# Causal mask of the attention scores moved from mask matmuls on the tensor engine to a fused pass with the row maximum on the vector engine

A Trainium2 kernel in raw Bass, reviewed for correctness before it was run.

## The reference

~~~python
import numpy as np
import jax
import jax.numpy as jnp
def _softmax(x, axis=-1):
    return jax.nn.softmax(x, axis=axis)
def _gelu(x):
    return jax.nn.gelu(x, approximate=True)
def _silu(x):
    return jax.nn.silu(x)
def _sigmoid(x):
    return jax.nn.sigmoid(x)
def _layernorm(x, axis=-1, eps=1e-05):
    m = jnp.mean(x, axis=axis, keepdims=True)
    v = jnp.var(x, axis=axis, keepdims=True)
    return (x - m) / jnp.sqrt(v + eps)
def _scatter_add(tgt, idx, src, axis=0):
    return tgt.at[idx].add(src)
def _segment_sum(src, seg, n):
    return jax.ops.segment_sum(src, seg, n)
kernel_name = 'mk_prb_d1_jaxref_r8_0a79ff'
def setup_inputs(seed: int=0):
    np.random.seed(seed)
    _w = jnp.asarray
    def _L0_attn_setup():
        import jax, jax.numpy as jnp
        import numpy as np
        D_MODEL = 128
        N_HEADS = 16
        D_HEAD = 64
        LAMBDA_INIT = 0.8
        key = jax.random.key(seed)
        ks = jax.random.split(key, 6)
        B, S = (2, 256)
        std = 0.02
        x = jax.random.normal(ks[0], (B, S, D_MODEL), dtype=jnp.float32)
        Wq = jax.random.normal(ks[1], (D_MODEL, 2 * N_HEADS * D_HEAD), dtype=jnp.float32) * std
        Wk = jax.random.normal(ks[2], (D_MODEL, 2 * N_HEADS * D_HEAD), dtype=jnp.float32) * std
        Wv = jax.random.normal(ks[3], (D_MODEL, 2 * N_HEADS * D_HEAD), dtype=jnp.float32) * std
        Wo = jax.random.normal(ks[4], (N_HEADS * D_HEAD, D_MODEL), dtype=jnp.float32) * std
        lq1 = jnp.zeros((D_HEAD,), dtype=jnp.float32)
        lk1 = jnp.zeros((D_HEAD,), dtype=jnp.float32)
        lq2 = jnp.zeros((D_HEAD,), dtype=jnp.float32)
        lk2 = jnp.zeros((D_HEAD,), dtype=jnp.float32)
        return {'x': x, 'Wq': Wq, 'Wk': Wk, 'Wv': Wv, 'Wo': Wo, 'lq1': lq1, 'lk1': lk1, 'lq2': lq2, 'lk2': lk2}
    _L0_attn_in = _L0_attn_setup()
    def _L0_ffn_setup():
        import jax, jax.numpy as jnp
        import numpy as np
        T, Z, D_DIM = (8, 256, 128)
        N_EXP, P_SLOT, H = (64, 32, 128)
        LN_EPS = 1e-05
        key = jax.random.key(seed)
        k = jax.random.split(key, 5)
        s = 0.02
        return {'x': jax.random.normal(k[0], (T, Z, D_DIM), dtype=jnp.float32), 'phi_w': jax.random.normal(k[1], (N_EXP * P_SLOT, D_DIM), dtype=jnp.float32) * s, 'phi_b': jax.random.normal(k[2], (N_EXP * P_SLOT,), dtype=jnp.float32) * s, 'expert_w': jax.random.normal(k[3], (N_EXP, D_DIM, H), dtype=jnp.float32) * s, 'expert_b': jax.random.normal(k[4], (N_EXP, H), dtype=jnp.float32) * s}
    _L0_ffn_in = _L0_ffn_setup()
    _d = {'L0_attn_x': _L0_attn_in['x'], 'L0_attn_Wq': _L0_attn_in['Wq'], 'L0_attn_Wk': _L0_attn_in['Wk'], 'L0_attn_Wv': _L0_attn_in['Wv'], 'L0_attn_Wo': _L0_attn_in['Wo'], 'L0_attn_lq1': _L0_attn_in['lq1'], 'L0_attn_lk1': _L0_attn_in['lk1'], 'L0_attn_lq2': _L0_attn_in['lq2'], 'L0_attn_lk2': _L0_attn_in['lk2'], 'L0_ffn_phi_w': _L0_ffn_in['phi_w'], 'L0_ffn_phi_b': _L0_ffn_in['phi_b'], 'L0_ffn_expert_w': _L0_ffn_in['expert_w'], 'L0_ffn_expert_b': _L0_ffn_in['expert_b']}
    _x0 = _d['L0_attn_x']
    _d['L0_attn_x'] = jax.random.normal(jax.random.fold_in(jax.random.key(seed), 1), (16, 256, 128), dtype=_x0.dtype)
    del _x0
    return _d
def reference(L0_attn_x, L0_attn_Wq, L0_attn_Wk, L0_attn_Wv, L0_attn_Wo, L0_attn_lq1, L0_attn_lk1, L0_attn_lq2, L0_attn_lk2, L0_ffn_phi_w, L0_ffn_phi_b, L0_ffn_expert_w, L0_ffn_expert_b):
    def _L0_attn_ref(x, Wq, Wk, Wv, Wo, lq1, lk1, lq2, lk2):
        import jax, jax.numpy as jnp
        import numpy as np
        D_MODEL = 128
        N_HEADS = 16
        D_HEAD = 64
        LAMBDA_INIT = 0.8
        B, S, D = x.shape
        h, dh = (N_HEADS, D_HEAD)
        q = (x @ Wq).reshape(B, S, 2, h, dh)
        k = (x @ Wk).reshape(B, S, 2, h, dh)
        v = (x @ Wv).reshape(B, S, 2, h, dh)
        q1, q2 = (q[:, :, 0], q[:, :, 1])
        k1, k2 = (k[:, :, 0], k[:, :, 1])
        v1, v2 = (v[:, :, 0], v[:, :, 1])
        scale = 1.0 / jnp.sqrt(jnp.asarray(dh, dtype=x.dtype))
        lam = jnp.exp(jnp.dot(lq1, lk1)) - jnp.exp(jnp.dot(lq2, lk2)) + LAMBDA_INIT
        causal = jnp.tril(jnp.ones((S, S), dtype=bool))
        neg_inf = jnp.asarray(-1e+30, dtype=x.dtype)
        s1 = jnp.einsum('bshd,bthd->bhst', q1, k1) * scale
        s2 = jnp.einsum('bshd,bthd->bhst', q2, k2) * scale
        s1 = jnp.where(causal, s1, neg_inf)
        s2 = jnp.where(causal, s2, neg_inf)
        a1 = jax.nn.softmax(s1, axis=-1)
        a2 = jax.nn.softmax(s2, axis=-1)
        o = jnp.einsum('bhst,bthd->bshd', a1, v1) - lam * jnp.einsum('bhst,bthd->bshd', a2, v2)
        o = o.reshape(B, S, h * dh) * (1.0 - LAMBDA_INIT)
        return o @ Wo
    def _L0_ffn_ref(x, phi_w, phi_b, expert_w, expert_b):
        import jax, jax.numpy as jnp
        import numpy as np
        T, Z, D_DIM = (8, 256, 128)
        N_EXP, P_SLOT, H = (64, 32, 128)
        LN_EPS = 1e-05
        t, z, d = x.shape
        n = expert_w.shape[0]
        p = phi_w.shape[0] // n
        logits = (jnp.einsum('tzd,ed->tze', x, phi_w) + phi_b).reshape(t, z, n, p)
        D = jax.nn.softmax(logits, axis=3)
        C = jax.nn.softmax(logits, axis=2)
        X_tilde = jnp.einsum('tznp,tzd->npd', D, x)
        X_tilde = jnp.clip(X_tilde, -33000.0, 65000.0)
        mu = jnp.mean(X_tilde, axis=-1, keepdims=True)
        var = jnp.mean(jnp.square(X_tilde - mu), axis=-1, keepdims=True)
        X_tilde = (X_tilde - mu) * jax.lax.rsqrt(var + LN_EPS)
        X_tilde = jnp.tanh(X_tilde)
        Y_tilde = jnp.einsum('npd,ndH->npH', X_tilde, expert_w) + expert_b[:, None, :]
        Y = jnp.einsum('tznp,npH->tzH', C, Y_tilde)
        return Y
    x = L0_attn_x
    xn = _layernorm(x, axis=-1)
    x = x + _L0_attn_ref(xn, L0_attn_Wq, L0_attn_Wk, L0_attn_Wv, L0_attn_Wo, L0_attn_lq1, L0_attn_lk1, L0_attn_lq2, L0_attn_lk2) + _L0_ffn_ref(xn, L0_ffn_phi_w, L0_ffn_phi_b, L0_ffn_expert_w, L0_ffn_expert_b)
    return x
_drawn_inputs = setup_inputs
def setup_inputs(seed=0):
    import zlib
    import numpy as np
    out = dict(_drawn_inputs(seed))
    spreads = {'L0_attn_lq1': (0.0, 2.0),
     'L0_attn_lk1': (0.0, 2.0),
     'L0_attn_lq2': (0.0, 0.8),
     'L0_attn_lk2': (0.0, 0.8)}
    factors = {'L0_attn_Wq': 8.0,
     'L0_attn_Wk': 8.0,
     'L0_attn_Wv': 8.0,
     'L0_attn_Wo': 8.0,
     'L0_ffn_phi_b': 64.0,
     'L0_ffn_phi_w': 8.0,
     'L0_ffn_expert_w': 8.0,
     'L0_ffn_expert_b': 55.394}
    for name, (base, spread) in spreads.items():
        noise = np.random.default_rng([zlib.crc32(name.encode()), seed]).standard_normal(out[name].shape)
        drawn = base * np.exp(spread * noise) if base else spread * noise
        out[name] = jnp.asarray(drawn.astype(out[name].dtype))
    for name, factor in factors.items():
        out[name] = (out[name] * factor).astype(out[name].dtype)
    return out
~~~

## The kernel before

This version passed the check below.

Parts that the change does not touch are left out, as marked.

~~~python
from contextlib import ExitStack
import numpy as np
import concourse.bass as bass
from concourse import mybir
from concourse.alu_op_type import AluOpType as ALU
F32 = mybir.dt.float32
F32R = mybir.dt.float32r
BF16 = mybir.dt.bfloat16
ACT = mybir.ActivationFunctionType
AX = mybir.AxisListType
P = 128
NB, S, D = 16, 256, 128
NT = NB * S
NTT = NT // P
DH = 64
NH = 16
NHH = 2 * NH
G = 4
NG = NHH // G
GV = G * DH
NPAIR = NB // 2
PT = 2 * S
NU = NG * NPAIR
NV = 2 * NU
NE, NP_, NS_ = 64, 32, 2048
NST = NS_ // P
BK = 512
EB = BK // NP_
LAMBDA_INIT = 0.8
OUT_SCALE = 1.0 - LAMBDA_INIT
SCORE_SCALE = DH ** -0.5
EPS = 1e-5
MASKED = -1e30
ITER = NTT
EW = NE // 8
def wait(eng, sem, value):
    if value > 0:
        eng.wait_ge(sem, value)
def live(i, n):
    return 0 <= i < n
def f32(ap):
    return ap.bitcast(F32)
def product3(pe, out, w_hi, w_lo, m_hi, m_lo, start=True, stop=True):
    pe.matmul(out, w_hi, m_hi, start=start, stop=False, skip_group_check=True)
    pe.matmul(out, w_hi, m_lo, start=False, stop=False, skip_group_check=True)
    return pe.matmul(out, w_lo, m_hi, start=False, stop=stop, skip_group_check=True)
def group_view(w, g):
    return w.rearrange("p (s k r e d) -> k e p s r d", s=2, r=2, e=2, d=DH)[g // 2, g % 2]
def load_projections(eng, env, g):
    raw = env["a_raw"][:].rearrange("p (n s r d) -> p n s r d", n=2, s=2, r=2)
    for n, name in enumerate(("wq", "wk")):
        eng.dma_start(raw[:, n], group_view(env[name], g)).then_inc(env["a_raw_in"], 16)
def load_values(eng, env, g):
    eng.dma_start(env["v_raw"][:].rearrange("p (s r d) -> p s r d", s=2, r=2),
                  group_view(env["wv"], g)).then_inc(env["v_raw_in"], 16)
# ... lines 56 to 59 left out
def value_halves(env):
    for n, scale in enumerate((OUT_SCALE, env["neg_lam"][:])):
        cols = slice(n * P, (n + 1) * P)
        yield scale, env["v_raw"][:, cols], [w[:, cols] for w in env["v_w"]]
def projections_high(nc, act, env, g):
    act.wait_ge(env["a_raw_in"], 32 * (g + 1))
# ... lines 66 to 70 left out
def values_high(nc, act, env, g):
    act.wait_ge(env["v_raw_in"], 16 * (g + 1))
    for scale, src, dst in value_halves(env):
        nc.scalar.activation(dst[0], src, ACT.Identity, scale=scale).then_inc(env["v_hi"], 1)
def values_low(nc, dve, env, g):
    for n, (scale, src, dst) in enumerate(value_halves(env)):
        dve.wait_ge(env["v_hi"], 2 * g + n + 1)
        nc.vector.scalar_tensor_tensor(out=dst[1], in0=src, scalar=scale, in1=f32(dst[0]), op0=ALU.mult,
                                       op1=ALU.subtract).then_inc(env["v_lo"], 1)
def output_high(nc, act, env, g):
# ... lines 81 to 86 left out
def setup_phase(nc, env):
    NBANK = 6
    with ExitStack() as ctx:
        def sb(name, shape, dt=F32):
            return ctx.enter_context(nc.sbuf_tensor(name, shape, dt))
        def sem(name):
            return ctx.enter_context(nc.semaphore(name))
# ... lines 94 to 106 left out
        ps = ctx.enter_context(nc.psum_tensor("ps_setup", [P, NBANK, BK], F32))
        x_loaded = [sem(f"x_loaded{c}") for c in range(4)]
        loaded = {n: sem("loaded_" + n) for n in ("phi", "l")}
        s_const = sem("s_const")
        job_done = sem("job_done")
        hi_out = sem("hi_out")
# ... lines 113 to 117 left out
        lam_exp = sem("lam_exp")
        ident, identb, mask = env["ident"], env["identb"], env["mask"]
        xT, phiT, x_sb, neg_lam = env["xT"], env["phiT"], env["xn"], env["neg_lam"]
        x_tiles = env["x"].rearrange("(t p) d -> p t d", p=P)
        QT = NTT // 4
        N_DVE = 5
        jobs = [("phi", i) for i in range(4)] + [("x", i) for i in range(8)]
        def parts(kind, i):
            return [t[:, i * BK:(i + 1) * BK] for t in (phiT if kind == "phi" else xT)]
        block = ctx.enter_context(nc.Block())
        @block.sync
        def _(sp):
            for c in (0, 2):
                sp.dma_start(x_sb[:, c * QT:(c + 1) * QT, :], x_tiles[:, c * QT:(c + 1) * QT, :]
                             ).then_inc(x_loaded[c], 16)
            for i, v in enumerate(("lq1", "lk1", "lq2", "lk2")):
                sp.dma_start(lqk[:, i, :], env[v].partition_broadcast(P)).then_inc(loaded["l"], 16)
            sp.dma_start(phi_w[:], env["phi_w"].rearrange("(t p) d -> p t d", p=P)).then_inc(loaded["phi"], 16)
            load_output(sp, env, 0)
            sp.dma_start(env["bias"][:], env["phi_b"].partition_broadcast(P)).then_inc(env["bias_in"], 16)
            for q in range(2):
                sp.wait_ge(hi_out, 4 + q + 1)
                sp.wait_ge(lo_out, 4 + q + 1)
                for h in range(2):
                    sp.dma_start(f32(env["xs"][q][h][:]), f32(xT[h][:, q * PT:(q + 1) * PT])
                                 ).then_inc(env["xs_in"][q], 16)
                if q == 0:
                    for h in range(2):
                        sp.dma_start(f32(env["fx"][h][:]), f32(xT[h][:, 0:P])).then_inc(env["fx_in"], 16)
        @block.gpsimd
        def _(pool):
            for t in (ident, identb):
                nc.gpsimd.memset(t[:], 0.0).then_inc(s_const, 1)
            nc.gpsimd.memset(mask[:], 0.0).then_inc(s_const, 1)
            pool.wait_ge(s_const, 3)
            for t in (ident, identb):
                nc.gpsimd.affine_select(out=t[:], in_=t[:], compare_op=ALU.not_equal, fill=1.0, base=0,
                                        pattern=[[-1, P]], channel_multiplier=1).then_inc(s_const, 1)
            nc.gpsimd.affine_select(out=mask[:], in_=mask[:], compare_op=ALU.is_ge, fill=MASKED, base=0,
                                    pattern=[[0, G], [-1, P]], channel_multiplier=1).then_inc(s_const, 1)
            nc.gpsimd.memset(env["o_acc"][:], 0.0)
            nc.gpsimd.memset(env["xt_acc"][:], 0.0)
        @block.scalar
        def _(act):
            for c in (1, 3):
                act.dma_start(x_sb[:, c * QT:(c + 1) * QT, :], x_tiles[:, c * QT:(c + 1) * QT, :]
                              ).then_inc(x_loaded[c], 16)
            load_projections(act, env, 0)
            load_values(act, env, 0)
            def take_hi(n):
                act.wait_ge(job_done, n + 1)
                nc.scalar.activation(parts(*jobs[n])[0], ps[:, n % NBANK, :], ACT.Copy).then_inc(hi_out, 1)
            act.wait_ge(ln_step, 1)
            nc.scalar.activation(root[:], var[:], ACT.Sqrt).then_inc(var_root, 1)
            act.wait_ge(lam_step, 2)
            nc.scalar.activation(lexp[:], ldot[:], ACT.Exp).then_inc(lam_exp, 1)
            for n in range(4):
                take_hi(n)
            projections_high(nc, act, env, 0)
            act.wait_ge(ln_step, 7)
            for t in range(4 * N_DVE, NTT):
                ins = nc.scalar.activation(x_sb[:, t, :], x_sb[:, t, :], ACT.Identity, bias=shift[:, t:t + 1],
                                           scale=rstd[:, t:t + 1])
                if t % 4 == 3:
                    ins.then_inc(xn_act, 1)
            for n in range(4, len(jobs)):
                take_hi(n)
# ... lines 185 to 188 left out
        def _(dve):
# ... lines 190 to 198 left out
            dve.drain()
            nc.vector.tensor_scalar(var[:], mv[:, :, 1], EPS, None, ALU.add).then_inc(ln_step, 1)
            dve.wait_ge(loaded["l"], 64)
            nc.vector.tensor_tensor(lprod[:], lqk[:, 0:4:2, :], lqk[:, 1:4:2, :], ALU.mult).then_inc(lam_step, 1)
            dve.wait_ge(lam_step, 1)
            nc.vector.tensor_reduce(ldot[:], lprod[:], AX.X, ALU.add).then_inc(lam_step, 1)
            dve.wait_ge(var_root, 1)
            nc.vector.reciprocal(quot[:], root[:]).then_inc(ln_step, 1)
            dve.wait_ge(ln_step, 2)
            nc.vector.tensor_tensor(quot[:], quot[:], var[:], ALU.mult).then_inc(ln_step, 1)
            dve.wait_ge(ln_step, 3)
            nc.vector.tensor_tensor(quot[:], quot[:], root[:], ALU.add).then_inc(ln_step, 1)
            dve.wait_ge(ln_step, 4)
            nc.vector.tensor_scalar(quot[:], quot[:], 0.5, None, ALU.mult).then_inc(ln_step, 1)
# ... lines 213 to 217 left out
            for t in range(4 * N_DVE):
                ins = nc.vector.tensor_scalar(x_sb[:, t, :], x_sb[:, t, :], mv[:, t, 0:1], rstd[:, t:t + 1],
                                              ALU.subtract, ALU.mult)
                if t % 4 == 3:
                    ins.then_inc(xn_dve, 1)
            def take_lo(n):
                hi, lo = parts(*jobs[n])
# ... lines 225 to 231 left out
            dve.wait_ge(lam_step, 3)
            nc.vector.tensor_scalar(neg_lam[:], lam[:], LAMBDA_INIT, -OUT_SCALE, ALU.add, ALU.mult).then_inc(lam_step, 1)
            for n in range(4, len(jobs)):
                take_lo(n)
# ... lines 236 to 238 left out
        def _(pe):
            pe.wait_ge(s_const, 6)
            for n, (kind, i) in enumerate(jobs):
                if n >= NBANK:
                    pe.wait_ge(hi_out, n - NBANK + 1)
# ... lines 244 to 255 left out
def main_phase(nc, env):
    with ExitStack() as ctx:
        def sb(name, shape, dt=F32):
            return ctx.enter_context(nc.sbuf_tensor(name, shape, dt))
        def psum(name, banks):
            return ctx.enter_context(nc.psum_tensor(name, [P, banks, BK], F32))
        def sem(name):
            return ctx.enter_context(nc.semaphore(name))
# ... lines 264 to 301 left out
        NQ = NST // 4
        NDVE = NST // 2
        LAST = NTT - 1
        BANKS = (dict(v0=0, v1=1, wo=0, lg=1, xt=0),
# ... lines 306 to 309 left out
        SB = (1, 2, 0)
# ... lines 311 to 325 left out
        PER = NPAIR // 2
# ... lines 327 to 396 left out
        def _(pe):
            last_use = {}
            def take_bank(b, by, count):
                if b in last_use:
                    wait(pe, *last_use[b])
                last_use[b] = (by, count)
                return ps_tu[:, b, :]
            def transposes(v, q, k):
                if k == 0:
                    pe.wait_ge(norm_done, v + 1)
                n = 3 * v + k
                bank = ps_t[:, (q + k) % 2, :]
                wait(pe, t_out, n - 1)
                for i in range(4):
                    if k == 2:
                        src = e1[q][:, slot_of(i), P:S]
                    elif i % 2 == 0:
                        src = e0[q][:, 2 * k + i // 2, :]
                    else:
                        src = e1[q][:, slot_of(2 * k + i // 2), 0:P]
                    mm = pe.transpose(bank[:, i * P:(i + 1) * P], src, ident[:])
                mm.then_inc(t_mm, 1)
            def scores(v, j, unit):
                b, q = j % 2, (j // 2) % 2
                if b == 0:
                    pe.wait_ge(qk_dve, 2 * (unit + 1))
                    pe.wait_ge(qk_act, 2 * (unit + 1))
                for n, k in enumerate(SB):
                    wait(pe, exp_done, 3 * (v - 1) + n + 1)
                    heads = G if k == 0 else 2
                    masked = ps_s[:, k, :].rearrange("p (h t) -> p h t", h=heads)
                    if k > 0:
                        masked = masked[:, :, P:S]
                    pe.matmul(masked, identb[:], mask[:, 0:heads, :], start=True, stop=False, skip_group_check=True)
                def head(i, tile):
                    rows, c0 = slice((i % 2) * DH, (i % 2 + 1) * DH), b * S
                    queries = qk[q][rows, i // 2, c0 + tile * P:c0 + (tile + 1) * P]
                    keys = qk[q][rows, 2 + i // 2, c0:c0 + (tile + 1) * P]
                    if tile == 0:
                        out = ps_s[:, 0, i * P:(i + 1) * P]
                    else:
                        out = ps_s[:, 1 + i % 2, (i // 2) * S:(i // 2 + 1) * S]
                    return pe.matmul(out, queries, keys, start=False, stop=True, skip_group_check=True)
                head(0, 1)
                head(1, 0)
                head(3, 0).then_inc(odd_half, 1)
                head(2, 1).then_inc(s_mm[1], 1)
                head(1, 1)
                head(3, 1).then_inc(s_mm[2], 1)
                pe.wait_ge(odd_half, v + 1)
                head(0, 0)
                head(2, 0).then_inc(s_mm[0], 1)
            def logits(t, j):
                pe.wait_ge(fx_in, 32 * (t + 1))
                out = take_bank(BANKS[j]["lg"], lg_out, 4 * t + j + 1)
                product3(pe, out, fx[0][:], fx[1][:], phiT[0][:, j * BK:(j + 1) * BK],
                         phiT[1][:, j * BK:(j + 1) * BK]).then_inc(lg_mm, 1)
            def dispatch(t, j):
                if j == 0:
                    pe.wait_ge(fxn_in, 16 * (t + 1))
                pe.wait_ge(d_norm, 4 * t + j + 1)
                out = take_bank(xt_bank(t, j), xt_out, 4 * t + j + 1)
                pe.matmul(out, fxn[:], bank_of(disp, t, j), start=True, stop=True).then_inc(xt_mm, 1)
            def output(v, j, unit):
                b, q = j % 2, (j // 2) % 2
                if b == 0:
                    pe.wait_ge(v_out, 2 * (unit + 1))
                    wait(pe, o_lo, unit)
                pe.wait_ge(t_out, 3 * (v + 1))
                for part in range(3):
                    for i in range(G) if part == 2 else (2 * part, 2 * part + 1):
                        rows, cols = slice((i % 2) * DH, (i % 2 + 1) * DH), slice(i * DH, (i + 1) * DH)
                        if part < 2:
                            mm = pe.matmul(ps_o[rows, 0, b * S:(b + 1) * S], v_sb[q][:, 2 * b, cols],
                                           pT[:, part, (i % 2) * S:(i % 2 + 1) * S],
                                           start=(b == 0 and part == 0), stop=False, skip_group_check=True)
                        else:
                            mm = pe.matmul(ps_o[rows, 0, b * S + P:(b + 1) * S], v_sb[q][:, 2 * b + 1, cols],
                                           pT[:, 2, i * P:(i + 1) * P], start=False, stop=(i >= G - 2),
                                           skip_group_check=True)
                mm.then_inc(av_mm, 1)
            def project(unit, q, g, i, b):
                if i == 0:
                    pe.wait_ge(env["a_hi"], g + 1)
                    pe.wait_ge(env["a_lo"], g + 1)
                    pe.wait_ge(xs_in[q], 32 * (unit // 2 + 1))
                out = take_bank(b, qk_dve if i < 2 else qk_act, 2 * unit + i % 2 + 1)
                product3(pe, out, a_w[0][:, i * P:(i + 1) * P], a_w[1][:, i * P:(i + 1) * P],
                         xs[q][0][:], xs[q][1][:]).then_inc(qk_mm, 1)
# ... lines 486 to 501 left out
            def step(it, j, g, kk):
# ... lines 503 to 508 left out
                if j % 2 == 1:
                    def qk_part(i):
                        if live(unit + 1, NU):
                            project(unit + 1, (j // 2 + 1) % 2, g + 1 if (kk, j) == (PER - 1, 3) else g, i, use[f"p{i}"])
                    turn(0)
                    qk_part(0)
# ... lines 515 to 518 left out
                    qk_part(3)
                else:
                    turn(0)
                    if live(unit, NU):
# ... lines 523 to 527 left out
                    if live(unit - 2, NU) and v != NV + 2:
                        times_wo(unit - 2, g - 1 if kk == 0 else g, use["wo"])
                if live(v, NV):
                    scores(v, j, unit)
# ... lines 532 to 556 left out
            for c in range(NQ):
                pe.wait_ge(xh_out, c + 1)
                for t in range(4 * c, 4 * c + 4):
                    for r in range(4):
                        e = 4 * t + r
                        mm = pe.matmul(free_banks[c][NP_ * r:NP_ * (r + 1), (t % 4) * P:(t % 4 + 1) * P],
                                       xhT[:, t * P + NP_ * r:t * P + NP_ * (r + 1)],
                                       expert_weights(env, e, 1)[:, 0, :], start=True, stop=True,
                                       skip_group_check=True)
                mm.then_inc(y_mm, 1)
        @block.scalar
        def _(act):
            def transposed_out(v, q, k):
                if live(v, NV):
                    act.wait_ge(t_mm, 3 * v + k + 1)
                    wait(act, av_mm, v)
                    nc.scalar.activation(pT[:, k, :], ps_t[:, (q + k) % 2, :], ACT.Copy).then_inc(t_out, 1)
            def softmax_exp(v, j):
                q = j % 2
                wait(act, t_mm, 3 * (v - 1))
                wait(act, inv_done, v - 1)
                for n, k in enumerate(SB):
                    act.wait_ge(max_done, 3 * v + n + 1)
                    heads, width = (G, P) if k == 0 else (2, S)
                    for i in range(heads):
                        h = i if k == 0 else 2 * (k - 1) + i
                        c = h if k == 0 else G + h
                        dst = e0[q][:, h, :] if k == 0 else e1[q][:, h, :]
                        ins = nc.scalar.activation(dst, ps_s[:, k, i * width:(i + 1) * width], ACT.Exp,
                                                   bias=neg_max[:, q, c:c + 1], accum_out=total[:, q, c:c + 1])
                    ins.then_inc(exp_done, 1)
            def take_v(unit, j, half):
                if live(unit, NU):
                    act.wait_ge(v_mm, 2 * unit + half + 1)
                    wait(act, av_mm, 2 * (unit - 1))
                    nc.scalar.activation(v_sb[(j // 2) % 2][:, 2 * half:2 * half + 2, :],
                                         ps_tu[:, BANKS[j][f"v{half}"], :].rearrange("p (t n) -> p t n", t=2),
                                         ACT.Copy).then_inc(v_out, 1)
            def take_keys(unit, q, i, b):
                act.wait_ge(qk_mm, G * unit + i + 1)
                nc.scalar.activation(qk[q][:, i, :], ps_tu[:, b, :], ACT.Copy).then_inc(qk_act, 1)
            def step(it, j, g, kk):
                v = 4 * it + j
                unit = 2 * it + j // 2
                if j % 2 == 0:
                    if live(unit - 2, NU):
                        act.wait_ge(av_mm, 2 * (unit - 1))
                        wait(act, wo_mm, unit - 2)
                        nc.scalar.activation(o_t[0][:], ps_o[:, 0, :], ACT.Copy).then_inc(o_hi, 1)
                    transposed_out(v - 2, j % 2, 0)
                    take_v(unit, j, 0)
                    transposed_out(v - 2, j % 2, 1)
                    take_v(unit, j, 1)
                    transposed_out(v - 2, j % 2, 2)
                else:
                    for k in range(3):
                        transposed_out(v - 2, j % 2, k)
# ... lines 614 to 617 left out
                if live(t, NTT):
                    act.wait_ge(c_sub, 4 * t + jj + 1)
                    bank = bank_of(logit, t, jj)
                    nc.scalar.activation(bank, bank, ACT.Exp).then_inc(c_exp, 1)
                t, jj = back(it, j, 1)
                if live(t, NTT):
                    act.wait_ge(d_sub, 4 * t + jj + 1)
                    bank = bank_of(disp, t, jj)
                    nc.scalar.activation(bank, bank, ACT.Exp).then_inc(d_exp, 1)
                if live(v, NV):
                    softmax_exp(v, j)
# ... lines 629 to 646 left out
            for c in range(NQ):
                part = xslot[:, 4 * c:4 * c + 4, :]
                if 4 * c < NDVE:
                    act.wait_ge(xhat, c + 1)
                    nc.scalar.activation(part, part, ACT.Tanh).then_inc(th, 1)
                else:
                    for t in range(4 * c, 4 * c + 4):
                        ins = nc.scalar.activation(xslot[:, t, :], xslot[:, t, :], ACT.Tanh, bias=shift[:, t:t + 1],
                                                   scale=rstd[:, t:t + 1])
                    ins.then_inc(th, 1)
            for c in range(NQ):
                act.wait_ge(xh_mm, c + 1)
                nc.scalar.activation(xhT[:, c * BK:(c + 1) * BK], free_banks[c], ACT.Copy).then_inc(xh_out, 1)
            for c in range(NQ):
                act.wait_ge(y_out, c + 1)
                part = slice(4 * c, 4 * c + 4)
                nc.scalar.activation(env["y_t"][0][:, part, :], env["eb"][:, part, :], ACT.Copy).then_inc(y_hi, 1)
        @block.vector
        def _(dve):
            def bank_max(v, j):
                q = j % 2
                for n, k in enumerate(SB):
                    dve.wait_ge(s_mm[k], v + 1)
                    if n == 0:
                        wait(dve, exp_done, 3 * (v - 1))
                    heads = G if k == 0 else 2
                    c = 0 if k == 0 else G + 2 * (k - 1)
                    nc.vector.tensor_reduce(neg_max[:, q, c:c + heads],
                                            ps_s[:, k, :].rearrange("p (h t) -> p h t", h=heads),
                                            AX.X, ALU.max, negate=True).then_inc(max_done, 1)
            def take_queries(unit, q, i, b):
                dve.wait_ge(qk_mm, G * unit + i + 1)
                nc.vector.tensor_scalar(qk[q][:, i, :], ps_tu[:, b, :], SCORE_SCALE, None, ALU.mult
                                        ).then_inc(qk_dve, 1)
            def next_queries(it, j, i):
                unit = 2 * it + j // 2 + 1
                if live(unit, NU):
                    take_queries(unit, (j // 2 + 1) % 2, i, BANKS[j][f"p{i}"])
            def take_slots(t, j):
                if live(t, NTT):
                    dve.wait_ge(xt_mm, 4 * t + j + 1)
                    wait(dve, xt_out, 4 * (t - 1) + j + 1)
                    acc = xt_acc[:, j * BK:(j + 1) * BK]
                    nc.vector.tensor_tensor(acc, ps_tu[:, xt_bank(t, j), :], acc, ALU.add).then_inc(xt_out, 1)
            def inverse(v, q):
                if live(v, NV):
                    dve.wait_ge(exp_done, 3 * v + 3)
                    wait(dve, norm_done, v - 1)
                    nc.vector.reciprocal(inv[:, q, :], total[:, q, :]).then_inc(inv_done, 1)
            def take_logits(t, j):
                if t == 0 and j == 0:
                    dve.wait_ge(bias_in, 16)
                dve.wait_ge(lg_mm, 4 * t + j + 1)
                if t >= 2:
                    dve.wait_ge(c_bank, 3 * (t - 2) + max(j, 1))
                    dve.wait_ge(c_stored[t % 2][j], 16 * (t // 2))
                nc.vector.tensor_tensor(bank_of(logit, t, j), ps_tu[:, BANKS[j]["lg"], :],
                                        bias[:, j * BK:(j + 1) * BK], ALU.add).then_inc(lg_out, 1)
            def group_max(t, j):
                n = 4 * t + j
                dve.wait_ge(lg_out, n + 1)
                wait(dve, d_sub, n - 3)
                nc.vector.tensor_reduce(gmax[:, j, :], by_expert(bank_of(logit, t, j)), AX.X,
                                        ALU.max).then_inc(g_done, 1)
            def slot_max(t, j):
                if live(t, NTT) and j > 0:
                    wait(dve, m_bank, 3 * t + j - 1)
                    wait(dve, m_done, t)
                    before = bank_of(logit, t, 0) if j == 1 else m_run[:]
                    nc.vector.tensor_tensor(m_run[:], before, bank_of(logit, t, j), ALU.max).then_inc(m_bank, 1)
            def slot_max_end(t):
                if live(t, NTT):
                    dve.wait_ge(m_bank, 3 * (t + 1))
                    wait(dve, m_done, t)
                    nc.vector.tensor_reduce(m_all[:, t % 2 * NP_:(t % 2 + 1) * NP_],
                                            m_run[:].rearrange("p (e s) -> p s e", s=NP_), AX.X,
                                            ALU.max).then_inc(m_done, 1)
            def dispatch_sum(t, j):
                if live(t, NTT):
                    dve.wait_ge(d_exp, 4 * t + j + 1)
                    nc.vector.tensor_reduce(dsum[:, j, :], by_expert(bank_of(disp, t, j)), AX.X,
                                            ALU.add).then_inc(d_sum, 1)
            def dispatch_inverse(t, j):
                if live(t, NTT):
# ... lines 731 to 734 left out
            def slot_sum(t):
                if live(t, NTT):
                    dve.wait_ge(c_bank, 3 * (t + 1))
                    wait(dve, c_sum, t)
                    nc.vector.tensor_reduce(c_all[:, t * NP_:(t + 1) * NP_],
                                            by_expert(c_run[:]).rearrange("p e s -> p s e"), AX.X,
                                            ALU.add).then_inc(c_sum, 1)
            def slot_inverse(t):
                if live(t, NTT):
                    dve.wait_ge(c_sum, t + 1)
                    part = c_all[:, t * NP_:(t + 1) * NP_]
                    nc.vector.reciprocal(part, part).then_inc(c_inv, 1)
            def take_wo(unit, b):
                dve.wait_ge(wo_mm, unit + 1)
                wait(dve, wo_out, unit)
                o = o_acc[:, (unit % NPAIR) * PT:(unit % NPAIR + 1) * PT]
                nc.vector.tensor_tensor(o, ps_tu[:, b, :], o, ALU.add).then_inc(wo_out, 1)
            def step(it, j, g, kk):
                v = 4 * it + j
# ... lines 754 to 795 left out
            for c in range(NQ):
                dve.wait_ge(xt_out, 4 * LAST + c + 1)
                part = xt_acc[:, c * BK:(c + 1) * BK]
                nc.vector.tensor_scalar(part, part, -33000.0, 65000.0, ALU.max, ALU.min).then_inc(clip_done, 1)
            for t in range(NST):
                if t % 4 == 0:
# ... lines 802 to 806 left out
            dve.drain()
            nc.vector.tensor_scalar(var[:], mv[:, :, 1], EPS, None, ALU.add).then_inc(ln2, 1)
            dve.wait_ge(root_done, 1)
            nc.vector.reciprocal(quot[:], root[:]).then_inc(ln2, 1)
            dve.wait_ge(ln2, 2)
            nc.vector.tensor_tensor(quot[:], quot[:], var[:], ALU.mult).then_inc(ln2, 1)
            dve.wait_ge(ln2, 3)
            nc.vector.tensor_tensor(quot[:], quot[:], root[:], ALU.add).then_inc(ln2, 1)
            dve.wait_ge(ln2, 4)
            nc.vector.tensor_scalar(quot[:], quot[:], 0.5, None, ALU.mult).then_inc(ln2, 1)
# ... lines 817 to 821 left out
            for t in range(NDVE):
                ins = nc.vector.tensor_scalar(xslot[:, t, :], xslot[:, t, :], mv[:, t, 0:1], rstd[:, t:t + 1],
                                              ALU.subtract, ALU.mult)
                if t % 4 == 3:
                    ins.then_inc(xhat, 1)
            for j in range(1, 4):
                dve.wait_ge(c_exp, 4 * LAST + j + 1)
                wait(dve, c_bank, 3 * LAST + j - 1)
                so_far = bank_of(logit, LAST, 0) if j == 1 else c_run[:]
                nc.vector.tensor_tensor(c_run[:], so_far, bank_of(logit, LAST, j), ALU.add).then_inc(c_bank, 1)
            slot_sum(LAST)
            dve.wait_ge(env["eb_in"], 64)
            eb, y_t = env["eb"], env["y_t"]
            for c in range(NQ + 1):
                if c < NQ:
                    dve.wait_ge(y_mm, c + 1)
                    part = slice(4 * c, 4 * c + 4)
                    nc.vector.tensor_tensor(eb[:, part, :], free_banks[c].rearrange("p (t h) -> p t h", t=4),
                                            eb[:, part, :], ALU.add).then_inc(y_out, 1)
                if c > 0:
                    dve.wait_ge(y_hi, c)
# ... lines 843 to 846 left out
        def _(pool):
            def step(it, j, g, kk):
# ... lines 849 to 863 left out
                def add_banks():
                    t, jj = back(it, j, 7)
                    if live(t, LAST) and jj > 0:
# ... lines 867 to 869 left out
                        so_far = bank_of(logit, t, 0) if jj == 1 else c_run[:]
                        nc.gpsimd.tensor_tensor(c_run[:], so_far, bank_of(logit, t, jj), ALU.add).then_inc(c_bank, 1)
                if it < ITER:
                    add_banks()
# ... lines 874 to 888 left out
            for c in range(2):
                pool.wait_ge(env["c_back_in"][c], 16)
                for i in range(4):
                    ins = normalise(nc.gpsimd, env, c, i)
                ins.then_inc(env["by_pool"], 1)
def expert_weights(env, first, count):
    place, at = env["ew"][first // EW]
# ... lines 896 to 907 left out
def combine_phase(nc, env):
    with ExitStack() as ctx:
        def sb(name, shape, dt=F32):
            return ctx.enter_context(nc.sbuf_tensor(name, shape, dt))
        def psum(name, banks):
            return ctx.enter_context(nc.psum_tensor(name, [P, banks, BK], F32))
        def sem(name):
            return ctx.enter_context(nc.semaphore(name))
        RL = 5
        R = 6
        LAG = 4
        NC = NST * NPAIR
# ... lines 920 to 931 left out
        NB_ = len(c_back)
        x_pair = env["x"].rearrange("(n t p) d -> n p t d", p=P, t=4)
        out_pair = env["out"].rearrange("(n t p) d -> n p t d", p=P, t=4)
        NG_ = 4 * NPAIR
# ... lines 936 to 961 left out
        def _(pool):
            for c in range(2, NG_):
                pool.wait_ge(c_back_in[c % NB_], 16 * (c // NB_ + 1))
                for i in range(3 if shares(c) else 4):
                    ins = normalise(nc.gpsimd, env, c, i)
                ins.then_inc(by_pool, 1)
        @block.tensor
        def _(pe):
# ... lines 970 to 1007 left out
        def _(dve):
            def add_x(p):
# ... lines 1010 to 1012 left out
                nc.vector.tensor_tensor(res[:, p % 2], ps_f[:, 0, :].rearrange("p (t d) -> p t d", t=4),
                                        xres[:, p % 2], ALU.add).then_inc(res_done, 1)
            def finish(p):
                dve.wait_ge(y_mm, NST * (p + 1))
                wait(dve, f_mm, p)
                nc.vector.tensor_tensor(fin[:], ps_y[:, p % 2, :], o_acc[:, p * PT:(p + 1) * PT],
                                        ALU.add).then_inc(fin_done, 1)
            for n in range(NC):
                p, st = divmod(n, NST)
# ... lines 1022 to 1028 left out
                                        ALU.subtract).then_inc(c_low, 1)
                if st == LAG + 2 and p > 0:
                    finish(p - 1)
                if st == 11 and p > 0:
                    add_x(p - 1)
            finish(NPAIR - 1)
            add_x(NPAIR - 1)
def shared_buffers(nc, ctx, env):
    def sb(name, shape, dt=F32):
        return ctx.enter_context(nc.sbuf_tensor(name, shape, dt))
    env["xs"] = [[sb(f"xs{q}{h}", [P, PT], F32R) for h in range(2)] for q in range(2)]
    env["a_raw"] = sb("a_raw", [P, G * P])
    env["v_raw"] = sb("v_raw", [P, GV])
    env["wo_raw"] = sb("wo_raw", [P, D])
    env["a_w"] = [sb(f"a_w{h}", [P, G * P], F32R) for h in range(2)]
    env["v_w"] = [sb(f"v_w{h}", [P, GV], F32R) for h in range(2)]
    env["wo_w"] = [sb(f"wo_w{h}", [P, D], F32R) for h in range(2)]
    env["fx"] = [sb(f"fx{h}", [P, P], F32R) for h in range(2)]
    env["bias"] = sb("bias", [P, NS_])
    env["neg_lam"] = sb("neg_lam", [P, 1])
    env["identb"] = sb("identb", [P, P], BF16)
    env["mask"] = sb("mask", [P, G, P], BF16)
    env["m_all"] = sb("m_all", [P, 2 * NP_])
def build(nc, x, wq, wk, wv, wo, lq1, lk1, lq2, lk2, phi_w, phi_b, expert_w, expert_b, out):
    with ExitStack() as ctx:
        def sb(name, shape, dt=F32):
            return ctx.enter_context(nc.sbuf_tensor(name, shape, dt))
        env = dict(x=x.rearrange("b s d -> (b s) d"), wq=wq, wk=wk, wv=wv, wo=wo, lq1=lq1, lk1=lk1, lq2=lq2, lk2=lk2,
                   phi_w=phi_w, phi_b=phi_b, expert_w=expert_w, expert_b=expert_b,
                   out=out.rearrange("b s d -> (b s) d"))
        def sem(name):
            return ctx.enter_context(nc.semaphore(name))
        for name in ("a_raw_in", "v_raw_in", "wo_raw_in", "a_hi", "a_lo", "v_hi", "v_lo", "wo_hi", "wo_lo", "fx_in",
                     "bias_in"):
            env[name] = sem(name)
        env["xs_in"] = [sem("xs_in0"), sem("xs_in1")]
        env["c_dram"] = nc.dram_tensor("c_scratch", [NTT, 4, P, BK], F32, kind="Internal").ap()
        env["ident"] = sb("ident", [P, P])
        xn = env["xn"] = sb("xn", [P, NTT, D])
        xT = env["xT"] = [sb(f"xT{h}", [P, NT], F32R) for h in range(2)]
        phiT = env["phiT"] = [sb(f"phiT{h}", [P, NS_], F32R) for h in range(2)]
        logit = env["logit"] = sb("logit", [P, 2 * NS_])
        disp = env["disp"] = sb("disp", [P, 2 * NS_])
# ... lines 1072 to 1089 left out
_INS = ["L0_attn_x", "L0_attn_Wq", "L0_attn_Wk", "L0_attn_Wv", "L0_attn_Wo", "L0_attn_lq1", "L0_attn_lk1",
        "L0_attn_lq2", "L0_attn_lk2", "L0_ffn_phi_w", "L0_ffn_phi_b", "L0_ffn_expert_w", "L0_ffn_expert_b"]
def kernel(**inputs):
    import concourse.bacc as bacc
    from concourse.bass_utils import run_bass_kernel_spmd as run
    nc = bacc.Bacc("TRN2", target_bir_lowering=False, num_devices=1)
    arrays, args = {}, []
    for name in _INS:
        a = np.ascontiguousarray(inputs[name])
        arrays[f"in_{name}"] = a
        args.append(nc.dram_tensor(f"in_{name}", a.shape, mybir.dt.from_np(a.dtype), kind="ExternalInput").ap())
    out = nc.dram_tensor("out_dram", (NB, S, D), F32, kind="ExternalOutput").ap()
    build(nc, *args, out)
    r = run(nc, [arrays], core_ids=[0])
    return r.results[0]["out_dram"]
~~~

## The change

The tensor engine no longer writes the causal mask into the score banks with identity matmuls. Only the score matmuls remain, and the first one into each bank carries the start flag. The vector engine adds a [P, S] mask to each head's scores, negates the sum into `e0`/`e1` and takes the running minimum as `neg_max`, all in one `tensor_tensor_reduce`. The scalar engine then takes the exponential in place in SBUF with `scale=-1.0`, so a score bank is free as soon as the vector engine has read it.

~~~diff
--- before.py
+++ after.py
@@ -30,8 +30,9 @@
 OUT_SCALE = 1.0 - LAMBDA_INIT
 SCORE_SCALE = DH ** -0.5
 EPS = 1e-5
 MASKED = -1e30
+HIGHEST = 3e38
 ITER = NTT
 EW = NE // 8
 def wait(eng, sem, value):
     if value > 0:
@@ -152,10 +153,10 @@
             pool.wait_ge(s_const, 3)
             for t in (ident, identb):
                 nc.gpsimd.affine_select(out=t[:], in_=t[:], compare_op=ALU.not_equal, fill=1.0, base=0,
                                         pattern=[[-1, P]], channel_multiplier=1).then_inc(s_const, 1)
-            nc.gpsimd.affine_select(out=mask[:], in_=mask[:], compare_op=ALU.is_ge, fill=MASKED, base=0,
-                                    pattern=[[0, G], [-1, P]], channel_multiplier=1).then_inc(s_const, 1)
+            nc.gpsimd.affine_select(out=mask[:, P:S], in_=mask[:, P:S], compare_op=ALU.is_ge, fill=MASKED, base=0,
+                                    pattern=[[-1, P]], channel_multiplier=1).then_inc(s_const, 1)
             nc.gpsimd.memset(env["o_acc"][:], 0.0)
             nc.gpsimd.memset(env["xt_acc"][:], 0.0)
         @block.scalar
         def _(act):
@@ -420,28 +421,27 @@
                 b, q = j % 2, (j // 2) % 2
                 if b == 0:
                     pe.wait_ge(qk_dve, 2 * (unit + 1))
                     pe.wait_ge(qk_act, 2 * (unit + 1))
-                for n, k in enumerate(SB):
-                    wait(pe, exp_done, 3 * (v - 1) + n + 1)
-                    heads = G if k == 0 else 2
-                    masked = ps_s[:, k, :].rearrange("p (h t) -> p h t", h=heads)
-                    if k > 0:
-                        masked = masked[:, :, P:S]
-                    pe.matmul(masked, identb[:], mask[:, 0:heads, :], start=True, stop=False, skip_group_check=True)
                 def head(i, tile):
                     rows, c0 = slice((i % 2) * DH, (i % 2 + 1) * DH), b * S
                     queries = qk[q][rows, i // 2, c0 + tile * P:c0 + (tile + 1) * P]
                     keys = qk[q][rows, 2 + i // 2, c0:c0 + (tile + 1) * P]
                     if tile == 0:
                         out = ps_s[:, 0, i * P:(i + 1) * P]
                     else:
                         out = ps_s[:, 1 + i % 2, (i // 2) * S:(i // 2 + 1) * S]
-                    return pe.matmul(out, queries, keys, start=False, stop=True, skip_group_check=True)
+                    return pe.matmul(out, queries, keys, start=(i, tile) in ((0, 1), (1, 0), (1, 1)), stop=True,
+                                     skip_group_check=True)
+                def free(k):
+                    wait(pe, max_done, 2 * G * (v - 1) + (2, 4, 8)[SB.index(k)])
+                free(1)
                 head(0, 1)
+                free(0)
                 head(1, 0)
                 head(3, 0).then_inc(odd_half, 1)
                 head(2, 1).then_inc(s_mm[1], 1)
+                free(2)
                 head(1, 1)
                 head(3, 1).then_inc(s_mm[2], 1)
                 pe.wait_ge(odd_half, v + 1)
                 head(0, 0)
@@ -574,17 +574,18 @@
             def softmax_exp(v, j):
                 q = j % 2
                 wait(act, t_mm, 3 * (v - 1))
                 wait(act, inv_done, v - 1)
+                done = 2 * G * v
                 for n, k in enumerate(SB):
-                    act.wait_ge(max_done, 3 * v + n + 1)
-                    heads, width = (G, P) if k == 0 else (2, S)
-                    for i in range(heads):
+                    for i in range(G if k == 0 else 2):
+                        done += 1
+                        act.wait_ge(max_done, done)
                         h = i if k == 0 else 2 * (k - 1) + i
                         c = h if k == 0 else G + h
                         dst = e0[q][:, h, :] if k == 0 else e1[q][:, h, :]
-                        ins = nc.scalar.activation(dst, ps_s[:, k, i * width:(i + 1) * width], ACT.Exp,
-                                                   bias=neg_max[:, q, c:c + 1], accum_out=total[:, q, c:c + 1])
+                        ins = nc.scalar.activation(dst, dst, ACT.Exp,
+                                                   bias=neg_max[:, q, c:c + 1], scale=-1.0, accum_out=total[:, q, c:c + 1])
                     ins.then_inc(exp_done, 1)
             def take_v(unit, j, half):
                 if live(unit, NU):
                     act.wait_ge(v_mm, 2 * unit + half + 1)
@@ -668,13 +669,16 @@
                 for n, k in enumerate(SB):
                     dve.wait_ge(s_mm[k], v + 1)
                     if n == 0:
                         wait(dve, exp_done, 3 * (v - 1))
-                    heads = G if k == 0 else 2
+                    heads, width, here = (G, P, mask[:, P:S]) if k == 0 else (2, S, mask[:])
                     c = 0 if k == 0 else G + 2 * (k - 1)
-                    nc.vector.tensor_reduce(neg_max[:, q, c:c + heads],
-                                            ps_s[:, k, :].rearrange("p (h t) -> p h t", h=heads),
-                                            AX.X, ALU.max, negate=True).then_inc(max_done, 1)
+                    for i in range(heads):
+                        part = ps_s[:, k, i * width:(i + 1) * width]
+                        dst = e0[q][:, i, :] if k == 0 else e1[q][:, 2 * (k - 1) + i, :]
+                        nc.vector.tensor_tensor_reduce(out=dst, in0=part, in1=here, scale=-1.0, scalar=HIGHEST,
+                                                       op0=ALU.add, op1=ALU.min, accum_out=neg_max[:, q, c + i:c + i + 1]
+                                                       ).then_inc(max_done, 1)
             def take_queries(unit, q, i, b):
                 dve.wait_ge(qk_mm, G * unit + i + 1)
                 nc.vector.tensor_scalar(qk[q][:, i, :], ps_tu[:, b, :], SCORE_SCALE, None, ALU.mult
                                         ).then_inc(qk_dve, 1)
@@ -1046,9 +1050,9 @@
     env["fx"] = [sb(f"fx{h}", [P, P], F32R) for h in range(2)]
     env["bias"] = sb("bias", [P, NS_])
     env["neg_lam"] = sb("neg_lam", [P, 1])
     env["identb"] = sb("identb", [P, P], BF16)
-    env["mask"] = sb("mask", [P, G, P], BF16)
+    env["mask"] = sb("mask", [P, S], BF16)
     env["m_all"] = sb("m_all", [P, 2 * NP_])
 def build(nc, x, wq, wk, wv, wo, lq1, lk1, lq2, lk2, phi_w, phi_b, expert_w, expert_b, out):
     with ExitStack() as ctx:
         def sb(name, shape, dt=F32):
~~~

## The check

The check is the build for the chip, then a run in the instruction-level simulator with its race detector on. The run must end, and the outputs must be finite and agree with the reference within bounds. The ways it can end:

A. it passes
B. a data race: two accesses to the same memory (SBUF, PSUM or DRAM) that nothing orders, a PSUM bank conflict among them
C. a semaphore race: a wait that different increments can meet, or an increment or clear that is not ordered with a wait and can change what the wait sees
D. deadlock or hang: instructions wait on each other for ever, whether the build finds the cycle, the simulator stops, or the run times out
E. NaN or inf turns up in an output or on the way
F. wrong values: finite, but they differ from the reference by more than the check allows
G. a read of memory that was never written or still holds another tile's data, or an access out of bounds
H. the build refuses the kernel: no space, an operand or instruction that the hardware rules do not allow, or a check of the builder such as low-precision accumulation
I. the chip stops the program with an error

## The review, before the run

**Start flags.** The score matmuls are issued in this order.
- (0,1) goes to bank 1.
- (1,0) and (3,0) go to bank 0.
- (2,1) goes to bank 1.
- (1,1) and (3,1) go to bank 2.
- (0,0) and (2,0) go to bank 0.

The start set `((0, 1), (1, 0), (1, 1))` is exactly the first matmul in each bank. By the Trainium skill's PSUM page, a start clears the written-bits of the whole bank over the quadrants written. The later heads use disjoint columns, so they overwrite. `output` already relies on this with `start=(b == 0 and part == 0)`.

Even and odd heads use different row halves. Bank 0 is the only bank that gets both, and `pe.wait_ge(odd_half, v + 1)` still separates them. Bank 0 across trips is covered by `free(0)`.

**Counts on `max_done`.** The vector engine adds 2 for bank 1, 2 for bank 2 and 4 for bank 0, so 8 = 2*G per `v`.
- `free(k)` waits for 8(v-1) + 2, 4 or 8 for banks 1, 2 and 0. These are exactly the counts at which the bank was last read for v-1.
- At v = 0 the values are -6, -4 and 0, so no wait is issued.
- The scalar engine starts at `done = 2 * G * v` and steps by one in the same SB order, so each exponential waits for its own head.
- The last value is 8*128 = 1024, which `fx_in` also reaches.

**`e0`/`e1`, which have a new writer.** This place deserves the least trust. `bank_max` writes `e0[q]` and `e1[q]` without waiting on `t_mm`. On the other engines, the earlier users of that buffer are trip v-2's exponential, its normalisation and its transposes.
- The exponential is covered by `wait(dve, exp_done, 3 * (v - 1))`.
- The normalisation comes before the transposes through `norm_done`.
- The transposes must come before `scores(v)` in tensor order. `turn(0)` is visible before it. The gaps before `scores` have room for the other two turns, and the scalar engine's order of `transposed_out` matches.
- The TensorE page says matmuls complete in program order, so `dve.wait_ge(s_mm[k], v + 1)` covers the transposes' reads. The kernel uses the same rule wherever only the last matmul of a run increments.

**Dropped `exp_done` wait on the tensor engine.** The scalar engine no longer reads `ps_s`, so the vector read is the only one to protect. Other shared buffers have waits of their own: `t_out` for `ps_t`, `take_bank` for `ps_tu`, `o_lo` for `ps_o`, and `av_mm` for `pT` and `v_sb`. `neg_max[q]` is protected by the explicit `exp_done` wait, and `total[q]` by `inv_done`.

**Deadlock.** Every new wait is implied by an older one at the same place or earlier, and the vector engine gains none. No cycle can appear.

**Mask.** `mask` is zeroed over [P, S], then columns P:S keep 0 where p - t >= 0 and take -1e30 elsewhere. Tile 0 uses `mask[:, P:S]`, and tile 1 uses the full row, whose first 128 keys are all visible. Both are right. `s_const` still reaches 6, and the vector engine's read follows through the tensor engine's wait and `s_mm`.

**Indices.** Banks 1 and 2 write `e1[q][:, 2 * (k - 1) + i, :]` and column `G + 2 * (k - 1) + i`. Bank 0 writes `e0[q][:, i, :]` and column i. The exponential uses the same ones.

**Numerics.** dst = -(s + mask) and neg_max = min(dst) = -max(s + mask). exp(-dst + neg_max) is therefore exp(s + mask - max). Masked entries give exp(-1e30) = 0, and 3e38 fits fp32. This needs `scale` to multiply the sum before both the write and the reduction, with `scalar` as the initial value, and the arguments fit that reading. A scale on `in0` alone would ruin the result.

**Build.** There is one PSUM input and one SBUF input, which the PSUM page allows. The output and accumulator are taken as fp32, since the fp32 `ident` transposes read `e0`. The bf16 `in1` and a `min` reduction are the remaining build doubts. The SBUF use shrinks.

Chances: A 0.76, B 0.06, C 0.01, D 0.02, E 0.01, F 0.05, G 0.01, H 0.07, I 0.01.

Forecast: A

## The result

The version passed the check.

## An earlier try

An earlier version of this change failed with a data race:

~~~text
PsumBankConflict: PSUM bank conflict (core 0): Activation READ(ps_s) and the earlier DVE WRITE(ps_s) both use PSUM bank 3, partitions 0-31, and nothing orders them: the earlier instruction is DVE instruction #116 and engine Activation is only synchronized with DVE instructions through #115. Two engines may not access one 2048-byte PSUM bank within the same 32-partition quadrant at the same time, reads included and whether or not their bytes overlap (here partitions 0-127 on DVE and 0-127 on Activation): the bank is one single-ported RAM per partition and the hardware does not arbitrate. On trn2 the NEFF runs to completion and NRT reports TRAINIUM_NC_ERROR_TYPE_PSUM_COLLISION (NRT_EXEC_COMPLETED_WITH_ERR, code 1004), a colliding read can return corrupted data and a colliding Activation or DVE write is mostly dropped; measured for every pairing of a PE write, an Activation read or write and a DVE read or write in one block, clean across quadrants and across banks. Order the two with a semaphore wait, or put them on different banks. (neuron-cc's scheduler fences such pairs, in a pass concourse does not run; Tile serializes the accesses to each PSUM bank.)
[cut]
~~~

From that version to this one:

~~~diff
--- before.py
+++ after.py
@@ -427,19 +427,19 @@
                     queries = qk[q][rows, i // 2, c0 + tile * P:c0 + (tile + 1) * P]
                     keys = qk[q][rows, 2 + i // 2, c0:c0 + (tile + 1) * P]
                     if tile == 0:
                         out = ps_s[:, 0, i * P:(i + 1) * P]
                     else:
                         out = ps_s[:, 1 + i % 2, (i // 2) * S:(i // 2 + 1) * S]
                     return pe.matmul(out, queries, keys, start=(i, tile) in ((0, 1), (1, 0), (1, 1)), stop=True,
                                      skip_group_check=True)
                 def free(k):
-                    wait(pe, exp_done, 3 * (v - 1) + SB.index(k) + 1)
+                    wait(pe, max_done, 2 * G * (v - 1) + (2, 4, 8)[SB.index(k)])
                 free(1)
                 head(0, 1)
                 free(0)
                 head(1, 0)
                 head(3, 0).then_inc(odd_half, 1)
                 head(2, 1).then_inc(s_mm[1], 1)
                 free(2)
                 head(1, 1)
                 head(3, 1).then_inc(s_mm[2], 1)
@@ -571,26 +571,25 @@
                     act.wait_ge(t_mm, 3 * v + k + 1)
                     wait(act, av_mm, v)
                     nc.scalar.activation(pT[:, k, :], ps_t[:, (q + k) % 2, :], ACT.Copy).then_inc(t_out, 1)
             def softmax_exp(v, j):
                 q = j % 2
                 wait(act, t_mm, 3 * (v - 1))
                 wait(act, inv_done, v - 1)
                 done = 2 * G * v
                 for n, k in enumerate(SB):
-                    heads, width = (G, P) if k == 0 else (2, S)
-                    for i in range(heads):
+                    for i in range(G if k == 0 else 2):
                         done += 1
                         act.wait_ge(max_done, done)
                         h = i if k == 0 else 2 * (k - 1) + i
                         c = h if k == 0 else G + h
                         dst = e0[q][:, h, :] if k == 0 else e1[q][:, h, :]
-                        ins = nc.scalar.activation(dst, ps_s[:, k, i * width:(i + 1) * width], ACT.Exp,
+                        ins = nc.scalar.activation(dst, dst, ACT.Exp,
                                                    bias=neg_max[:, q, c:c + 1], scale=-1.0, accum_out=total[:, q, c:c + 1])
                     ins.then_inc(exp_done, 1)
             def take_v(unit, j, half):
                 if live(unit, NU):
                     act.wait_ge(v_mm, 2 * unit + half + 1)
                     wait(act, av_mm, 2 * (unit - 1))
                     nc.scalar.activation(v_sb[(j // 2) % 2][:, 2 * half:2 * half + 2, :],
                                          ps_tu[:, BANKS[j][f"v{half}"], :].rearrange("p (t n) -> p t n", t=2),
                                          ACT.Copy).then_inc(v_out, 1)
@@ -669,19 +668,20 @@
                 q = j % 2
                 for n, k in enumerate(SB):
                     dve.wait_ge(s_mm[k], v + 1)
                     if n == 0:
                         wait(dve, exp_done, 3 * (v - 1))
                     heads, width, here = (G, P, mask[:, P:S]) if k == 0 else (2, S, mask[:])
                     c = 0 if k == 0 else G + 2 * (k - 1)
                     for i in range(heads):
                         part = ps_s[:, k, i * width:(i + 1) * width]
-                        nc.vector.tensor_tensor_reduce(out=part, in0=part, in1=here, scale=-1.0, scalar=HIGHEST,
+                        dst = e0[q][:, i, :] if k == 0 else e1[q][:, 2 * (k - 1) + i, :]
+                        nc.vector.tensor_tensor_reduce(out=dst, in0=part, in1=here, scale=-1.0, scalar=HIGHEST,
                                                        op0=ALU.add, op1=ALU.min, accum_out=neg_max[:, q, c + i:c + i + 1]
                                                        ).then_inc(max_done, 1)
             def take_queries(unit, q, i, b):
                 dve.wait_ge(qk_mm, G * unit + i + 1)
                 nc.vector.tensor_scalar(qk[q][:, i, :], ps_tu[:, b, :], SCORE_SCALE, None, ALU.mult
                                         ).then_inc(qk_dve, 1)
             def next_queries(it, j, i):
                 unit = 2 * it + j // 2 + 1
                 if live(unit, NU):
~~~

## Which parts matter

Each of these was run through the same check:

- the change without its part at lines 156 to 430 (from `nc.gpsimd.affine_select(out=mask[:], in_=mask[:], compare_op=ALU.is_ge`) of the kernel before: was refused by the build ("IndexError: too many indices for AP: access pattern is 2-dimensional, but 3 were indexed /   line 551, in _: run(step) /   line 332, in run: step(it, j, it // PER, it % PER)")
- the change without its part at lines 672 to 1050 (from `heads = G if k == 0 else 2`) of the kernel before: was refused by the build ("IndexError: slice (Some(128), Some(256), None) for dimension 1 is out of range [0, 4] for [128, 4, 128] /   line 1103, in kernel: build(nc, *args, out) /   line 1087, in build: setup_phase(nc, env)")

## Why

**The handoff per head.** The earlier try decides this place. There the vector pass wrote in place (`out=part`), and the scalar engine read `ps_s` after waiting for its own head with `act.wait_ge(max_done, done)`.

A score bank holds two or four heads, and the unit of conflict is the bank within a 32-partition quadrant; here both engines use all 128 partitions. The detector named a scalar read and a vector write of one bank. The scalar engine was synchronised with the vector engine through #115, and the write was #116. That fits the next head's pass running in the same bank while the previous head is exponentiated. Columns that do not overlap do not help.

In this version `out=dst` goes to `e0`/`e1`, and the exponential is `activation(dst, dst, ...)`. In the score handoff as printed, the scalar engine no longer touches `ps_s`. Neighbouring heads in `e0`/`e1` are separate SBUF bytes, so a wait per head is enough there.

**Freeing a bank.** The vector engine is now the last reader, so `free(k)` waits on `max_done`. Each `v` adds 2 for bank 1, 2 for bank 2 and 4 for bank 0. The tuple `(2, 4, 8)[SB.index(k)]` on base `2 * G * (v - 1)` is the running total after each bank.
- At v = 1 the waits are 2, 8 and 4 in code order. At v = 0 none is issued.
- A base of 3 per `v`, as before the change, would be too low a count and could let scores overwrite a bank still being read, unless some other wait happened to cover it (not run).
- Moving `free` to `max_done` while the exponential still read `ps_s` would leave that read unprotected by `free` and could also race (not run).

**Start flags.** The mask matmul used to clear each bank's written-bits. Now (0,1), (1,0) and (1,1) do it, and each is the first matmul issued in its bank. The later heads there use other columns with clear bits and overwrite. With no start flag left, the bits would stay set and each later trip would add to old scores (not run). The Trainium skill's page "PSUM — Partial Sum Buffer" gives these rules. `odd_half` still keeps the two row halves apart in bank 0.

**The new writer of `e0`/`e1`.** The old guard `wait(act, t_mm, 3 * (v - 1))` sits on the scalar engine, but the vector engine now writes first.
- `wait(dve, exp_done, 3 * (v - 1))` covers trip v-2's exponentials and its reads of `neg_max`.
- The transposes of v-2 are covered through `dve.wait_ge(s_mm[k], v + 1)` if the tensor engine issues them before `scores(v)`; another chain of waits may also cover them, but the calls that would show either lie in lines left out.

The passing run, with the detector on, shows that an order exists. The printed lines do not show all of it.

**Mask and numbers.** Keys P:S carry the triangle and keys 0:P are zero. So `mask[:, P:S]` serves tile 0 and `mask[:]` serves tile 1. The output is -(s + mask), and its minimum is -max. `scale=-1.0` with `bias=neg_max` then gives exp(s + mask - max). The values agreed with the reference, so `scale` acts on the sum, as this needs. Dropping `scale=-1.0` from the exponential would turn the sign (not run).

**The two partial runs.** Both were refused over the mask's shape. In one, three indices met the new 2-D mask. In the other, `P:S` was cut from a dimension of 4. They show that the parts belong together. They say nothing about ordering or start flags.

## On a chip

The Trainium skill's PSUM page says a bank collision on trn2 lets the program finish with status 1004 and wrong data, so the absence of such pairs matters on silicon; the simulator's detector found none in this version. Nothing shown measures `tensor_tensor_reduce` on a chip with a PSUM input, a bf16 SBUF input and a `min` accumulation, so its exact arithmetic there stays open.

## The review in hindsight

The forecast was right. The deciding step was counting `max_done` as 2, 2 and 4 in SB order against `(2, 4, 8)`, together with "The scalar engine no longer reads `ps_s`, so the vector read is the only one to protect." The second half is what separates this version from the one that raced.

The review named the new writer of `e0`/`e1` as the place to trust least, which was well chosen: the old `t_mm` guard stayed on the scalar engine. One step of its argument, "The gaps before `scores` have room for the other two turns", rests on lines left out. The run confirms that some order exists, not that particular chain.

One gap is real. The review did not say why a wait per head is safe in SBUF and would not be in PSUM. That is the rule on which the earlier try failed.

## What to carry to other kernels

When a handoff between two engines is split into pieces smaller than a PSUM bank, a semaphore count per piece is not enough while both engines touch that bank in the same 32-partition quadrant: a conflict needs no shared bytes. Move the handed-over data to SBUF or hand over whole banks, then let the wait that frees the bank follow its new last reader, with the increments recounted. If the data moves to an SBUF buffer, check also that its new writer is ordered after every earlier reader and writer of that buffer. When a matmul that carried the start flag is removed, check that the first remaining matmul in each bank and quadrant carries it, and that no later start there falls inside a group still accumulating.
